# A change to a kernel

A Trainium2 kernel in raw Bass. Each change is traced through the code before it is run; then its result is given, and at the end why.

## The inputs

The reference program's inputs, by name, type and shape:

~~~text
x: float32 [32, 56, 56, 512]
L0_conv_w1: float32 [8, 64, 16]
L0_conv_b1: float32 [128]
L0_conv_bn1_g: float32 [128]
L0_conv_bn1_b: float32 [128]
L0_conv_bn1_m: float32 [128]
L0_conv_bn1_v: float32 [128]
L0_conv_dw_w: float32 [3, 3, 1, 128]
L0_conv_dw_b: float32 [128]
L0_conv_bn2_g: float32 [128]
L0_conv_bn2_b: float32 [128]
L0_conv_bn2_m: float32 [128]
L0_conv_bn2_v: float32 [128]
L0_conv_bn3_g: float32 [128]
L0_conv_bn3_b: float32 [128]
L0_conv_bn3_m: float32 [128]
L0_conv_bn3_v: float32 [128]
L0_conv_w2: float32 [8, 16, 64]
L0_conv_b2: float32 [512]
L0_conv_bn4_g: float32 [512]
L0_conv_bn4_b: float32 [512]
L0_conv_bn4_m: float32 [512]
L0_conv_bn4_v: float32 [512]
L1_conv_w1: float32 [8, 64, 16]
L1_conv_b1: float32 [128]
L1_conv_bn1_g: float32 [128]
L1_conv_bn1_b: float32 [128]
L1_conv_bn1_m: float32 [128]
L1_conv_bn1_v: float32 [128]
L1_conv_dw_w: float32 [3, 3, 1, 128]
L1_conv_dw_b: float32 [128]
L1_conv_bn2_g: float32 [128]
L1_conv_bn2_b: float32 [128]
L1_conv_bn2_m: float32 [128]
L1_conv_bn2_v: float32 [128]
L1_conv_bn3_g: float32 [128]
L1_conv_bn3_b: float32 [128]
L1_conv_bn3_m: float32 [128]
L1_conv_bn3_v: float32 [128]
L1_conv_w2: float32 [8, 16, 64]
L1_conv_b2: float32 [512]
L1_conv_bn4_g: float32 [512]
L1_conv_bn4_b: float32 [512]
L1_conv_bn4_m: float32 [512]
L1_conv_bn4_v: float32 [512]
~~~

## The kernel

This version passes the check below.

~~~python
from contextlib import ExitStack
import numpy as np
import concourse.bass as bass
from concourse import mybir
ALU = mybir.AluOpType
ACT = mybir.ActivationFunctionType
F32 = mybir.dt.float32
F32R = mybir.dt.float32r
LAYERS = 2
IMAGES, H, W, C = 32, 56, 56, 512
GROUPS = 8
HID = C // 4
EPS = 1e-3
P = 128
UNITS = 4
ROWS = H // UNITS
TILE = 2 * W
TILES = ROWS // 2
UPIX = ROWS * W
PARTS = ((0, 4), (4, 3))
CHUNKS = C // P
PW, PH = W + 2, H + 2
TOTAL = IMAGES * UNITS
LAG_DW0, LAG_MID, LAG_DW1, LAG_OUT = 1, 2, 4, 6
PEELED = -(-LAG_OUT // UNITS)
BN = 3 + CHUNKS
NBN = LAYERS * BN
TAPS = 9
COLS = 5 * NBN + LAYERS * TAPS
ROWLEN = LAYERS * (HID + C)
def conv_stack_kernel(nc, x, cols, gamma_row, var_row, w1, w2, masks, ident, out):
    x_v = x.rearrange("n (u t r) w c -> (n u) (r w) t c", u=UNITS, t=TILES)
    out_v = out.rearrange("n (u t r) w c -> (n u) (r w) t c", u=UNITS, t=TILES)
    with ExitStack() as ctx:
        def sb(name, shape, dt=F32):
            return ctx.enter_context(nc.sbuf_tensor(name, shape, dt))
        def sem(name):
            return ctx.enter_context(nc.semaphore(name))
        x_sb = sb("x_sb", [TILE, UNITS, TILES, C])
        xt_sb = sb("xt_sb", [P, CHUNKS, UPIX])
        h_sb = [sb(f"h{n}_sb", [P, PH, PW]) for n in range(LAYERS)]
        acc_sb = [sb(f"acc{n}_sb", [P, ROWS, W]) for n in range(LAYERS)]
        q_hi = [sb(f"q{n}_hi", [P, n + 1, UPIX], F32R) for n in range(LAYERS)]
        q_lo = [sb(f"q{n}_lo", [P, n + 1, UPIX], F32R) for n in range(LAYERS)]
        mid_sb = sb("mid_sb", [P, UNITS, CHUNKS, UPIX])
        out_sb = sb("out_sb", [P, 2, TILES, C])
        ident_sb = sb("ident_sb", [P, P])
        cols_sb = sb("cols_sb", [P, COLS])
        w1_sb = sb("w1_sb", [P, LAYERS, CHUNKS, HID // CHUNKS])
        w2_hi = sb("w2_hi", [P, LAYERS, C], F32R)
        w2_lo = sb("w2_lo", [P, LAYERS, C], F32R)
        scale_c = sb("scale_c", [P, NBN])
        shift_c = sb("shift_c", [P, NBN])
        tmp_c = sb("tmp_c", [P, NBN])
        taps_sb = sb("taps_sb", [P, LAYERS, TAPS])
        beta_sb = sb("beta_sb", [P, LAYERS])
        bias4_sb = sb("bias4_sb", [P, LAYERS, CHUNKS])
        scratch = out_sb[:, :, :, :].rearrange("p s t c -> p (s t c)")
        place = [0]
        def carve(n):
            place[0] += n
            return scratch[:, place[0] - n:place[0]]
        var_all, gamma_all, root_all, inv_all = (carve(NBN + ROWLEN) for _ in range(4))
        w2_in, masks_in = carve(LAYERS * C // GROUPS), carve(GROUPS)
        w2_f = carve(C)
        w1_f = carve(LAYERS * HID)
        scale_r = inv_all[:, NBN:]
        ps = ctx.enter_context(nc.psum_tensor("ps", [P, 8, 512], F32))
        x_loaded = [[sem(f"x_loaded_{u}_{part}") for part in range(2)] for u in range(UNITS)]
        params_loaded = sem("params_loaded")
        prep = sem("prep")
        roots = sem("roots")
        bias_sums = sem("bias_sums")
        w2_placed = sem("w2_placed")
        w2_split = sem("w2_split")
        borders = sem("borders")
        blocks = sem("blocks")
        t0_filled = sem("t0_filled")
        xt_ready = sem("xt_ready")
        c1_filled = [sem(f"c1_{n}_filled") for n in range(LAYERS)]
        h_ready = [sem(f"h{n}_ready") for n in range(LAYERS)]
        taps_done = [sem(f"taps{n}_done") for n in range(LAYERS)]
        qh_ready = [sem(f"q{n}_hi_ready") for n in range(LAYERS)]
        ql_ready = [sem(f"q{n}_lo_ready") for n in range(LAYERS)]
        mid_filled = sem("mid_filled")
        mid_ready = sem("mid_ready")
        mid_biased = sem("mid_biased")
        o_filled = sem("o_filled")
        o_ready = sem("o_ready")
        stored = [[sem(f"stored_{s}_{part}") for part in range(2)] for s in range(2)]
        PREP_STEPS = 64
        def span(part):
            first, n = PARTS[part]
            return first * TILE, (first + n) * TILE
        def active(s, lag):
            return not isinstance(s, int) or 0 <= s - lag < TOTAL
        def run_steps(eng, step, last):
            for s in range(PEELED * UNITS):
                step(s, s % UNITS, s // UNITS)
            with_tail = (last - TOTAL) // UNITS if last < TOTAL else 0
            end = IMAGES + with_tail
            with eng.Fori(PEELED, end) as i:
                for u in range(UNITS):
                    step(UNITS * i + u, u, i)
            for s in range(end * UNITS, TOTAL + LAG_OUT):
                step(s, s % UNITS, s // UNITS)
        block = ctx.enter_context(nc.Block())
        @block.sync
        def _(sp):
            def load(v, u):
                for part, (t, n) in enumerate(PARTS):
                    sp.dma_start(x_sb[:, u, t:t + n, :], x_v[v][:, t:t + n, :]).then_inc(x_loaded[u][part], 16)
            sp.dma_start(ident_sb[:, :], ident).then_inc(params_loaded, 16)
            load(0, 0)
            sp.dma_start(cols_sb[:, :], cols).then_inc(params_loaded, 16)
            sp.dma_start(var_all[:, NBN:], var_row.partition_broadcast(P)).then_inc(params_loaded, 16)
            sp.dma_start(gamma_all[:, NBN:], gamma_row.partition_broadcast(P)).then_inc(params_loaded, 16)
            sp.dma_start(w2_in, w2).then_inc(params_loaded, 16)
            sp.dma_start(masks_in, masks).then_inc(params_loaded, 16)
            sp.wait_ge(blocks, 1)
            half = P // 2
            w1_f4 = w1_f.rearrange("p (l c m) -> p l c m", l=LAYERS, c=CHUNKS)
            for l in range(LAYERS):
                for t in range(2):
                    src = w1[l].rearrange("(c t) k d -> t k c d", t=2)[t]
                    sp.dma_start(w1_f4[half * t:half * (t + 1), l, :, 16 * t:16 * (t + 1)], src)\
                      .then_inc(params_loaded, 16)
            load(1, 1)
            def store(z, s, u, part):
                sp.wait_ge(o_ready, TILES * z + PARTS[part][0] + PARTS[part][1])
                t, n = PARTS[part]
                sp.dma_start(out_v[z][:, t:t + n, :], out_sb[0:TILE, s, t:t + n, :]).then_inc(stored[s][part], 16)
            def step(s, u, i):
                if active(s, LAG_OUT):
                    store(s - LAG_OUT, u % 2, u, 0)
                if active(s, -2):
                    if active(s, LAG_MID):
                        sp.wait_ge(mid_filled, 8 * (s - LAG_MID + 1))
                    load(s + 2, (u + 2) % UNITS)
                if active(s, LAG_OUT):
                    store(s - LAG_OUT, u % 2, u, 1)
            run_steps(sp, step, TOTAL - UNITS)
            for s in range(2):
                for part in range(2):
                    sp.wait_ge(stored[s][part], 16 * (TOTAL // 2))
        @block.gpsimd
        def _(pool):
            w1_zero = w1_f
            nc.gpsimd.memset(w1_zero, 0.0).then_inc(blocks, 1)
            for n in range(LAYERS):
                nc.gpsimd.memset(h_sb[n][:, :, :], 0.0).then_inc(borders, 1)
        @block.tensor
        def _(pe):
            pe.wait_ge(params_loaded, 16 * (6 + 2 * LAYERS))
            def bias_matmuls():
                for l in range(LAYERS):
                    pe.wait_ge(prep, PREP_STEPS + 2 * l + 1)
                    for c in range(CHUNKS):
                        mm = pe.matmul(ps[:, 4 + l, c:c + 1], w2_f[:, P * c:P * (c + 1)], beta_sb[:, l:l + 1],
                                       start=True, stop=True, skip_group_check=True)
                    mm.then_inc(bias_sums, 1)
            def transpose_item(s, u, i, j):
                part, cp = divmod(j, 2)
                if cp == 0:
                    pe.wait_ge(x_loaded[u][part], 16 * (i + 1))
                if j >= 2:
                    pe.wait_ge(xt_ready, 4 * s + j - 1)
                elif active(s, LAG_MID + 1):
                    pe.wait_ge(mid_ready, 8 * (s - LAG_MID - 1) + 2 * (j + 3))
                elif active(s, 1):
                    pe.wait_ge(xt_ready, 4 * (s - 1) + j + 3)
                first, n = PARTS[part]
                for k in range(2):
                    c = 2 * cp + k
                    for t in range(n):
                        tr = pe.transpose(ps[:, 2 * (j % 2) + k, TILE * t:TILE * (t + 1)],
                                          x_sb[:, u, first + t, P * c:P * (c + 1)], ident_sb[0:TILE, 0:TILE])
                tr.then_inc(t0_filled, 1)
            def conv1(n, v, part, src, ready, per_part, bank_free):
                pe.wait_ge(ready, 2 * per_part * v + per_part * (part + 1))
                if bank_free is not None:
                    pe.wait_ge(bank_free[0], bank_free[1] + part + 1)
                a, b = span(part)
                for c in range(CHUNKS):
                    mm = pe.matmul(ps[32 * c:32 * (c + 1), 6 + part, 0:b - a], w1_sb[:, n, c, :],
                                   src[:, c, a:b], start=True, stop=True)
                mm.then_inc(c1_filled[n], 1)
            def conv1_mid(s, u, part, lag):
                w = s - lag
                if active(s, lag - LAG_MID):
                    free = (h_ready[0], 2 * (s - lag + LAG_MID))
                else:
                    free = (h_ready[1], 2 * (w - 1))
                conv1(1, w, part, mid_sb[:, (u - lag) % UNITS, :, :], mid_ready, 4, free)
            def mid_item(s, u, j):
                w = s - LAG_MID
                uw = (u - LAG_MID) % UNITS
                part, cp = divmod(j, 2)
                if j == 0:
                    pe.wait_ge(ql_ready[0], w + 1)
                if j >= 2:
                    pe.wait_ge(mid_ready, 8 * w + 2 * (j - 1))
                elif active(s, 0):
                    pe.wait_ge(xt_ready, 4 * s + j + 3)
                else:
                    pe.wait_ge(mid_ready, 8 * (w - 1) + 2 * (j + 3))
                a, b = span(part)
                first, n = PARTS[part]
                for k in range(2):
                    c = 2 * cp + k
                    bank = 2 * (j % 2) + k
                    for m, (wt, q) in enumerate(((w2_hi, q_hi[0]), (w2_lo, q_hi[0]), (w2_hi, q_lo[0]))):
                        pe.matmul(ps[:, bank, 0:b - a], wt[:, 0, P * c:P * (c + 1)], q[:, 0, a:b],
                                  start=(m == 0), stop=(m == 2))
                    for t in range(n):
                        tr = pe.matmul(ps[:, bank, TILE * t:TILE * (t + 1)],
                                       x_sb[:, uw, first + t, P * c:P * (c + 1)], ident_sb[0:TILE, 0:TILE],
                                       start=False, stop=True, is_transpose=True, skip_group_check=True)
                    tr.then_inc(mid_filled, 1)
            def out_tile(s, u, t):
                z = s - LAG_OUT
                uz = (u - LAG_OUT) % UNITS
                bank = 4 + (u + t) % 2
                if t == 0:
                    pe.wait_ge(ql_ready[1], z + 1)
                    pe.wait_ge(mid_biased, 4 * (z + 1))
                if not isinstance(z, int) or z > 0 or t >= 2:
                    pe.wait_ge(o_ready, TILES * z + t - 1)
                cut = slice(TILE * t, TILE * (t + 1))
                for m, (q, wt) in enumerate(((q_hi[1], w2_hi), (q_hi[1], w2_lo), (q_lo[1], w2_hi))):
                    pe.matmul(ps[0:TILE, bank, :], q[:, uz % 2, cut], wt[:, 1, :], start=(m == 0), stop=(m == 2))
                for c in range(CHUNKS):
                    tr = pe.matmul(ps[0:TILE, bank, P * c:P * (c + 1)], mid_sb[:, uz, c, cut], ident_sb[:, :],
                                   start=False, stop=True, is_transpose=True, skip_group_check=True)
                tr.then_inc(o_filled, 1)
            def step(s, u, i):
                here, mid, late = active(s, 0), active(s, LAG_MID), active(s, LAG_OUT)
                for j in range(4):
                    if here:
                        transpose_item(s, u, i, j)
                    if j == 0 and active(s, LAG_MID + 1):
                        conv1_mid(s, u, 1, LAG_MID + 1)
                    if late:
                        out_tile(s, u, j)
                if late:
                    out_tile(s, u, 4)
                if here:
                    if active(s, LAG_MID + 1):
                        free = (h_ready[1], 2 * (s - LAG_MID - 1))
                    else:
                        free = (h_ready[0], 2 * (s - 1)) if active(s, 1) else None
                    for part in range(2):
                        conv1(0, s, part, xt_sb, xt_ready, 2, free)
                if mid:
                    mid_item(s, u, 0)
                    mid_item(s, u, 1)
                if late:
                    out_tile(s, u, 5)
                    out_tile(s, u, 6)
                if mid:
                    mid_item(s, u, 2)
                    conv1_mid(s, u, 0, LAG_MID)
                    mid_item(s, u, 3)
            pe.wait_ge(prep, PREP_STEPS)
            bias_matmuls()
            pe.wait_ge(prep, PREP_STEPS + 2 * LAYERS)
            run_steps(pe, step, TOTAL)
        @block.scalar
        def _(act):
            act.wait_ge(prep, 2)
            nc.scalar.activation(root_all, inv_all, ACT.Sqrt).then_inc(roots, 1)
            act.wait_ge(prep, PREP_STEPS + 2 * LAYERS)
            act.wait_ge(borders, LAYERS)
            def x_item(s, j):
                part, cp = divmod(j, 2)
                act.wait_ge(t0_filled, 4 * s + j + 1)
                if cp == 0 and active(s, 1):
                    act.wait_ge(c1_filled[0], 2 * (s - 1) + part + 1)
                a, b = span(part)
                pair = 2 * (j % 2)
                nc.scalar.copy(xt_sb[:, 2 * cp:2 * cp + 2, a:b], ps[:, pair:pair + 2, 0:b - a]).then_inc(xt_ready, 1)
            def h_part(n, v, uv, part, old):
                act.wait_ge(c1_filled[n], 2 * v + part + 1)
                if old:
                    act.wait_ge(taps_done[n], TAPS * (v - 2))
                a, b = span(part)
                r0 = 1 + ROWS * uv + a // W
                nc.scalar.activation(
                    h_sb[n][:, r0:r0 + (b - a) // W, 1:1 + W],
                    ps[:, 6 + part, 0:b - a].rearrange("p (r w) -> p r w", w=W),
                    ACT.Relu, bias=shift_c[:, BN * n:BN * n + 1]).then_inc(h_ready[n], 1)
            def h1_part(s, u, part, lag):
                h_part(1, s - lag, (u - lag) % UNITS, part, active(s, lag + 3))
            def mid_item(s, u, j):
                w = s - LAG_MID
                uw = (u - LAG_MID) % UNITS
                part, cp = divmod(j, 2)
                if cp == 0 and active(s, LAG_OUT):
                    act.wait_ge(o_filled, TILES * (w - 4) + PARTS[part][0] + PARTS[part][1])
                a, b = span(part)
                for k in range(2):
                    c = 2 * cp + k
                    act.wait_ge(mid_filled, 8 * w + 2 * j + k + 1)
                    nc.scalar.activation(mid_sb[:, uw, c, a:b], ps[:, 2 * (j % 2) + k, 0:b - a], ACT.Relu,
                                         bias=bias4_sb[:, 0, c:c + 1]).then_inc(mid_ready, 1)
            def add_bias(s, u, c):
                w = s - LAG_MID - 1
                uw = (u - LAG_MID - 1) % UNITS
                if c == 0:
                    act.wait_ge(c1_filled[1], 2 * w + 2)
                    act.wait_ge(mid_ready, 8 * w + 8)
                nc.scalar.activation(mid_sb[:, uw, c, :], mid_sb[:, uw, c, :], ACT.Identity,
                                     bias=bias4_sb[:, 1, c:c + 1]).then_inc(mid_biased, 1)
            def q_high(n, y, uy, slot_read):
                act.wait_ge(taps_done[n], TAPS * (y + 1))
                if slot_read is not None:
                    act.wait_ge(*slot_read)
                nc.scalar.copy(q_hi[n][:, uy % (n + 1), :], acc_sb[n][:, :, :].rearrange("p r w -> p (r w)")).then_inc(qh_ready[n], 1)
            def out_tile(s, u, t):
                z = s - LAG_OUT
                slot = u % 2
                act.wait_ge(o_filled, TILES * z + t + 1)
                for part in range(2):
                    if t == PARTS[part][0] and active(s, LAG_OUT + 2):
                        act.wait_ge(stored[slot][part], stores_before(s, u) * 16)
                nc.scalar.activation(out_sb[0:TILE, slot, t, :], ps[0:TILE, 4 + (u + t) % 2, :], ACT.Relu)\
                  .then_inc(o_ready, 1)
            def stores_before(s, u):
                if isinstance(s, int):
                    return (s - LAG_OUT) // 2
                return image[0] * (UNITS // 2) + (u - LAG_OUT) // 2
            image = [None]
            def step(s, u, i):
                image[0] = i
                here, mid, late = active(s, 0), active(s, LAG_MID), active(s, LAG_OUT)
                for j in range(4):
                    if here:
                        x_item(s, j)
                    if j == 0 and active(s, LAG_MID + 1):
                        h1_part(s, u, 1, LAG_MID + 1)
                    if late:
                        out_tile(s, u, j)
                    if j == 1 and active(s, 1 + LAG_DW0):
                        y = s - 1 - LAG_DW0
                        q_high(0, y, (u - 1 - LAG_DW0) % UNITS,
                               (mid_filled, 8 * y) if active(s, 2 + LAG_DW0) else None)
                    if j == 3 and active(s, 1 + LAG_DW1):
                        y = s - 1 - LAG_DW1
                        q_high(1, y, (u - 1 - LAG_DW1) % UNITS,
                               (o_filled, TILES * (y - 1)) if active(s, 3 + LAG_DW1) else None)
                if late:
                    out_tile(s, u, 4)
                if here:
                    for part in range(2):
                        h_part(0, s, u, part, active(s, 3))
                if active(s, LAG_MID + 1):
                    add_bias(s, u, 0)
                    add_bias(s, u, 1)
                if mid:
                    mid_item(s, u, 0)
                    mid_item(s, u, 1)
                if late:
                    out_tile(s, u, 5)
                    out_tile(s, u, 6)
                if mid:
                    mid_item(s, u, 2)
                    h1_part(s, u, 0, LAG_MID)
                    mid_item(s, u, 3)
                if active(s, LAG_MID + 1):
                    add_bias(s, u, 2)
                    add_bias(s, u, 3)
            run_steps(act, step, TOTAL)
        @block.vector
        def _(dve):
            done = [0]
            def then(ins):
                done[0] += 1
                ins.then_inc(prep, 1)
                dve.wait_ge(prep, done[0])
            dve.wait_ge(params_loaded, 16 * (6 + 2 * LAYERS))
            nc.vector.tensor_copy(gamma_all[:, 0:NBN], cols_sb[:, NBN:2 * NBN])
            nc.vector.tensor_scalar(var_all[:, 0:NBN], cols_sb[:, 0:NBN], EPS, None, ALU.add)
            then(nc.vector.tensor_scalar(var_all[:, NBN:], var_all[:, NBN:], EPS, None, ALU.add))
            then(nc.vector.reciprocal(inv_all, var_all))
            dve.wait_ge(roots, 1)
            then(nc.vector.reciprocal(var_all, root_all))
            then(nc.vector.tensor_tensor(var_all, var_all, inv_all, ALU.mult))
            then(nc.vector.tensor_tensor(root_all, root_all, var_all, ALU.add))
            then(nc.vector.scalar_tensor_tensor(out=inv_all, in0=root_all, scalar=0.5, in1=gamma_all,
                                                op0=ALU.mult, op1=ALU.mult))
            nc.vector.tensor_copy(scale_c[:, :], inv_all[:, 0:NBN])
            then(nc.vector.tensor_tensor(tmp_c[:, :], cols_sb[:, 4 * NBN:5 * NBN], cols_sb[:, 2 * NBN:3 * NBN],
                                         ALU.subtract))
            then(nc.vector.tensor_tensor(tmp_c[:, :], tmp_c[:, :], scale_c[:, :], ALU.mult))
            then(nc.vector.tensor_tensor(shift_c[:, :], tmp_c[:, :], cols_sb[:, 3 * NBN:4 * NBN], ALU.add))
            for l in range(LAYERS):
                b2, b3 = BN * l + 1, BN * l + 2
                raw = cols_sb[:, 5 * NBN + TAPS * l:5 * NBN + TAPS * (l + 1)]
                nc.vector.tensor_scalar(taps_sb[:, l, :], raw, scale_c[:, b2:b2 + 1], scale_c[:, b3:b3 + 1],
                                        ALU.mult, ALU.mult)
                nc.vector.tensor_scalar(beta_sb[:, l:l + 1], shift_c[:, b2:b2 + 1], scale_c[:, b3:b3 + 1],
                                        shift_c[:, b3:b3 + 1], ALU.mult, ALU.add)
                then(nc.vector.tensor_tensor(
                    w1_sb[:, l, :, :].rearrange("p c m -> p (c m)"), w1_f[:, HID * l:HID * (l + 1)],
                    scale_r[:, HID * l:HID * (l + 1)], ALU.mult))
            nc.vector.tensor_copy(tmp_c[:, 0:1], tmp_c[:, 1:2]).then_inc(prep, PREP_STEPS - done[0])
            done[0] = PREP_STEPS
            dve.wait_ge(prep, done[0])
            per = C // GROUPS
            for l in range(LAYERS):
                if l:
                    dve.wait_ge(bias_sums, l)
                src = w2_in[:, per * l:per * (l + 1)]
                for g in range(GROUPS):
                    last = nc.vector.tensor_scalar(w2_f[:, per * g:per * (g + 1)], src, masks_in[:, g:g + 1], None,
                                                   ALU.mult)
                last.then_inc(w2_placed, 1)
                dve.wait_ge(w2_placed, l + 1)
                r0 = LAYERS * HID + C * l
                nc.vector.tensor_tensor(w2_f, w2_f, scale_r[:, r0:r0 + C], ALU.mult).then_inc(prep, 1)
                dve.wait_ge(prep, PREP_STEPS + 2 * l + 1)
                nc.vector.tensor_copy(w2_hi[:, l, :], w2_f).then_inc(w2_split, 1)
                dve.wait_ge(w2_split, l + 1)
                nc.vector.tensor_tensor(w2_lo[:, l, :], w2_f, w2_hi[:, l, :].bitcast(F32), ALU.subtract)
                dve.wait_ge(bias_sums, l + 1)
                nc.vector.tensor_tensor(bias4_sb[:, l, :], ps[:, 4 + l, 0:CHUNKS],
                                        shift_c[:, BN * l + 3:BN * (l + 1)], ALU.add).then_inc(prep, 1)
                dve.wait_ge(prep, PREP_STEPS + 2 * l + 2)
            def tap(n, y, uy, k):
                dy, dx = divmod(k, 3)
                window = h_sb[n][:, ROWS * uy + dy:ROWS * uy + dy + ROWS, dx:dx + W]
                w = taps_sb[:, n, k:k + 1]
                if k == 0:
                    if not isinstance(y, int) or y > 0:
                        dve.wait_ge(ql_ready[n], y)
                    ins = nc.vector.tensor_scalar(acc_sb[n][:, :, :], window, w, None, ALU.mult)
                else:
                    dve.wait_ge(taps_done[n], TAPS * y + k)
                    ins = nc.vector.scalar_tensor_tensor(out=acc_sb[n][:, :, :], in0=window, scalar=w,
                                                         in1=acc_sb[n][:, :, :], op0=ALU.mult, op1=ALU.add)
                ins.then_inc(taps_done[n], 1)
            def q_low(n, y, uy):
                dve.wait_ge(qh_ready[n], y + 1)
                nc.vector.tensor_tensor(q_lo[n][:, uy % (n + 1), :], acc_sb[n][:, :, :].rearrange("p r w -> p (r w)"),
                                        q_hi[n][:, uy % (n + 1), :].bitcast(F32), ALU.subtract).then_inc(ql_ready[n], 1)
            def step(s, u, i):
                on = [active(s, LAG_DW0), active(s, LAG_DW1)]
                ys = [s - LAG_DW0, s - LAG_DW1]
                us = [(u - LAG_DW0) % UNITS, (u - LAG_DW1) % UNITS]
                for n in range(LAYERS):
                    if on[n]:
                        more = 1 if us[n] < UNITS - 1 else 0
                        dve.wait_ge(h_ready[n], 2 * (ys[n] + 1) + more)
                for k in range(TAPS):
                    for n in range(LAYERS):
                        if on[n]:
                            tap(n, ys[n], us[n], k)
                for n in range(LAYERS):
                    if on[n]:
                        q_low(n, ys[n], us[n])
            run_steps(dve, step, TOTAL)
_BNS = [(1, "b1"), (2, "dw_b"), (3, None), (4, "b2")]
def _hidden(v):
    return v.reshape(HID // GROUPS, GROUPS, *v.shape[1:]).swapaxes(0, 1).reshape(v.shape)
def _columns(inputs, what):
    cols = []
    for l in range(LAYERS):
        for n, conv_bias in _BNS:
            name = what or conv_bias
            if what:
                v = np.asarray(inputs[f"L{l}_conv_bn{n}_{what}"])
            elif conv_bias:
                v = np.asarray(inputs[f"L{l}_conv_{conv_bias}"])
            else:
                v = np.zeros(HID, np.float32)
            if n in (2, 3):
                v = _hidden(v)
            cols += list(v.reshape(-1, P))
    return cols
def kernel(**inputs):
    import concourse.bacc as bacc
    from concourse.bass_utils import run_bass_kernel_spmd
    cols = [c for what in ("v", "g", "m", "b", None) for c in _columns(inputs, what)]
    for l in range(LAYERS):
        cols += list(_hidden(np.asarray(inputs[f"L{l}_conv_dw_w"]).reshape(TAPS, HID).T).T)
    rows = {w: np.concatenate([np.asarray(inputs[f"L{l}_conv_bn{n}_{w}"]) for n in (1, 4) for l in range(LAYERS)])
            for w in "gv"}
    w2 = np.concatenate([_hidden(np.asarray(inputs[f"L{l}_conv_w2"]).reshape(HID, C // GROUPS))
                         for l in range(LAYERS)], axis=1)
    group = _hidden(np.arange(HID) // (HID // GROUPS))
    arrays = {
        "x": np.ascontiguousarray(inputs["x"]),
        "cols": np.ascontiguousarray(np.stack(cols, axis=1)),
        "gamma_row": rows["g"],
        "var_row": rows["v"],
        "w1": np.stack([np.asarray(inputs[f"L{l}_conv_w1"]) for l in range(LAYERS)]),
        "w2": np.ascontiguousarray(w2),
        "masks": (group[:, None] == np.arange(GROUPS)).astype(np.float32),
        "ident": np.eye(P, dtype=np.float32),
    }
    nc = bacc.Bacc("TRN2", target_bir_lowering=False, num_devices=1)
    aps = [nc.dram_tensor(n, a.shape, mybir.dt.from_np(a.dtype), kind="ExternalInput").ap() for n, a in arrays.items()]
    out = nc.dram_tensor("out", (IMAGES, H, W, C), F32, kind="ExternalOutput").ap()
    conv_stack_kernel(nc, *aps, out)
    r = run_bass_kernel_spmd(nc, [arrays], core_ids=[0])
    return r.results[0]["out"]
~~~

## The check

Each version is built for the chip and then run in the instruction-level simulator with its race detector on. The run must end, and the outputs must be finite and agree with the reference within bounds. A version can fail by a data race, a semaphore race, a deadlock, NaN or inf, wrong values, a read of memory that it has not written, or a refusal by the build. The simulator fills memory that was never written with NaN and refuses most reads of bytes that still belong to an earlier tile.

## Change 1, to the kernel above

~~~diff
--- before.py
+++ after.py
@@ -23,7 +23,10 @@
 TOTAL = IMAGES * UNITS
 LAG_DW0, LAG_MID, LAG_DW1, LAG_OUT = 1, 2, 4, 6
 PEELED = -(-LAG_OUT // UNITS)
-BN = 3 + CHUNKS
+HALVES = 2
+HROWS = HID // HALVES
+HALF_C = C // HALVES
+BN = 3 + CHUNKS + 2
 NBN = LAYERS * BN
 TAPS = 9
 COLS = 5 * NBN + LAYERS * TAPS
@@ -39,9 +42,9 @@
         x_sb = sb("x_sb", [TILE, UNITS, TILES, C])
         xt_sb = sb("xt_sb", [P, CHUNKS, UPIX])
         h_sb = [sb(f"h{n}_sb", [P, PH, PW]) for n in range(LAYERS)]
-        acc_sb = [sb(f"acc{n}_sb", [P, ROWS, W]) for n in range(LAYERS)]
-        q_hi = [sb(f"q{n}_hi", [P, n + 1, UPIX], F32R) for n in range(LAYERS)]
-        q_lo = [sb(f"q{n}_lo", [P, n + 1, UPIX], F32R) for n in range(LAYERS)]
+        acc_sb = [sb(f"acc{n}_sb", [P, 2, ROWS, W]) for n in range(LAYERS)]
+        q_hi = [sb(f"q{n}_hi", [P, UPIX], F32R) for n in range(LAYERS)]
+        stack = [sb(f"stack{n}", [P, n + 1, HALVES, UPIX], F32R) for n in range(LAYERS)]
         mid_sb = sb("mid_sb", [P, UNITS, CHUNKS, UPIX])
         out_sb = sb("out_sb", [P, 2, TILES, C])
         ident_sb = sb("ident_sb", [P, P])
@@ -61,7 +64,7 @@
             place[0] += n
             return scratch[:, place[0] - n:place[0]]
         var_all, gamma_all, root_all, inv_all = (carve(NBN + ROWLEN) for _ in range(4))
-        w2_in, masks_in = carve(LAYERS * C // GROUPS), carve(GROUPS)
+        w2_in, masks_in = carve(LAYERS * HALVES * C // GROUPS), carve(GROUPS // HALVES)
         w2_f = carve(C)
         w1_f = carve(LAYERS * HID)
         scale_r = inv_all[:, NBN:]
@@ -79,15 +82,23 @@
         xt_ready = sem("xt_ready")
         c1_filled = [sem(f"c1_{n}_filled") for n in range(LAYERS)]
         h_ready = [sem(f"h{n}_ready") for n in range(LAYERS)]
+        tap0_done = sem("tap0_done")
         taps_done = [sem(f"taps{n}_done") for n in range(LAYERS)]
         qh_ready = [sem(f"q{n}_hi_ready") for n in range(LAYERS)]
         ql_ready = [sem(f"q{n}_lo_ready") for n in range(LAYERS)]
+        stacked = [[sem(f"stacked{n}_{k}") for k in range(n + 1)] for n in range(LAYERS)]
         mid_filled = sem("mid_filled")
         mid_ready = sem("mid_ready")
         mid_biased = sem("mid_biased")
         o_filled = sem("o_filled")
         o_ready = sem("o_ready")
         stored = [[sem(f"stored_{s}_{part}") for part in range(2)] for s in range(2)]
+        STACKED = 16 * 2 * HALVES
+        def stacked_wait(eng, n, v, u):
+            if n == 0:
+                eng.wait_ge(stacked[0][0], STACKED * (v + 1))
+            else:
+                eng.wait_ge(stacked[1][u % 2], STACKED * (v // 2 + 1))
         PREP_STEPS = 64
         def span(part):
             first, n = PARTS[part]
@@ -130,15 +141,32 @@
                 sp.wait_ge(o_ready, TILES * z + PARTS[part][0] + PARTS[part][1])
                 t, n = PARTS[part]
                 sp.dma_start(out_v[z][:, t:t + n, :], out_sb[0:TILE, s, t:t + n, :]).then_inc(stored[s][part], 16)
+            def stack_halves(n, y, uy, read):
+                if read is not None:
+                    sp.wait_ge(*read)
+                slot = uy % (n + 1)
+                low = acc_sb[n][:, uy % 2, :, :].rearrange("p r w -> p (r w)")
+                for k, (ready, src) in enumerate(((qh_ready[n], q_hi[n][:, :].bitcast(F32)), (ql_ready[n], low))):
+                    sp.wait_ge(ready, y + 1)
+                    for h in range(HALVES):
+                        sp.dma_start(stack[n][HROWS * k:HROWS * (k + 1), slot, h, :].bitcast(F32), src[h::HALVES, :])\
+                          .then_inc(stacked[n][slot], 16)
             def step(s, u, i):
                 if active(s, LAG_OUT):
                     store(s - LAG_OUT, u % 2, u, 0)
+                    store(s - LAG_OUT, u % 2, u, 1)
+                if active(s, LAG_DW0):
+                    y = s - LAG_DW0
+                    stack_halves(0, y, (u - LAG_DW0) % UNITS,
+                                 (mid_filled, 8 * y) if active(s, LAG_DW0 + 1) else None)
+                if active(s, LAG_DW1):
+                    y = s - LAG_DW1
+                    stack_halves(1, y, (u - LAG_DW1) % UNITS,
+                                 (o_filled, TILES * (y - 1)) if active(s, LAG_DW1 + 2) else None)
                 if active(s, -2):
                     if active(s, LAG_MID):
                         sp.wait_ge(mid_filled, 8 * (s - LAG_MID + 1))
                     load(s + 2, (u + 2) % UNITS)
-                if active(s, LAG_OUT):
-                    store(s - LAG_OUT, u % 2, u, 1)
             run_steps(sp, step, TOTAL - UNITS)
             for s in range(2):
                 for part in range(2):
@@ -156,7 +184,9 @@
                 for l in range(LAYERS):
                     pe.wait_ge(prep, PREP_STEPS + 2 * l + 1)
                     for c in range(CHUNKS):
-                        mm = pe.matmul(ps[:, 4 + l, c:c + 1], w2_f[:, P * c:P * (c + 1)], beta_sb[:, l:l + 1],
+                        h = HROWS * (P * c // HALF_C)
+                        mm = pe.matmul(ps[:, 4 + l, c:c + 1], w2_f[h:h + HROWS, P * c:P * (c + 1)],
+                                       beta_sb[h:h + HROWS, l:l + 1],
                                        start=True, stop=True, skip_group_check=True)
                     mm.then_inc(bias_sums, 1)
             def transpose_item(s, u, i, j):
@@ -197,7 +227,7 @@
                 uw = (u - LAG_MID) % UNITS
                 part, cp = divmod(j, 2)
                 if j == 0:
-                    pe.wait_ge(ql_ready[0], w + 1)
+                    stacked_wait(pe, 0, w, uw)
                 if j >= 2:
                     pe.wait_ge(mid_ready, 8 * w + 2 * (j - 1))
                 elif active(s, 0):
@@ -209,9 +239,9 @@
                 for k in range(2):
                     c = 2 * cp + k
                     bank = 2 * (j % 2) + k
-                    for m, (wt, q) in enumerate(((w2_hi, q_hi[0]), (w2_lo, q_hi[0]), (w2_hi, q_lo[0]))):
-                        pe.matmul(ps[:, bank, 0:b - a], wt[:, 0, P * c:P * (c + 1)], q[:, 0, a:b],
-                                  start=(m == 0), stop=(m == 2))
+                    for wt in (w2_hi, w2_lo):
+                        pe.matmul(ps[:, bank, 0:b - a], wt[:, 0, P * c:P * (c + 1)],
+                                  stack[0][:, 0, P * c // HALF_C, a:b], start=(wt is w2_hi), stop=(wt is w2_lo))
                     for t in range(n):
                         tr = pe.matmul(ps[:, bank, TILE * t:TILE * (t + 1)],
                                        x_sb[:, uw, first + t, P * c:P * (c + 1)], ident_sb[0:TILE, 0:TILE],
@@ -222,13 +252,16 @@
                 uz = (u - LAG_OUT) % UNITS
                 bank = 4 + (u + t) % 2
                 if t == 0:
-                    pe.wait_ge(ql_ready[1], z + 1)
+                    stacked_wait(pe, 1, z, uz)
                     pe.wait_ge(mid_biased, 4 * (z + 1))
                 if not isinstance(z, int) or z > 0 or t >= 2:
                     pe.wait_ge(o_ready, TILES * z + t - 1)
                 cut = slice(TILE * t, TILE * (t + 1))
-                for m, (q, wt) in enumerate(((q_hi[1], w2_hi), (q_hi[1], w2_lo), (q_lo[1], w2_hi))):
-                    pe.matmul(ps[0:TILE, bank, :], q[:, uz % 2, cut], wt[:, 1, :], start=(m == 0), stop=(m == 2))
+                for h in range(HALVES):
+                    cols_h = slice(HALF_C * h, HALF_C * (h + 1))
+                    for wt in (w2_hi, w2_lo):
+                        pe.matmul(ps[0:TILE, bank, cols_h], stack[1][:, uz % 2, h, cut], wt[:, 1, cols_h],
+                                  start=(h == 0 and wt is w2_hi), stop=(wt is w2_lo), skip_group_check=True)
                 for c in range(CHUNKS):
                     tr = pe.matmul(ps[0:TILE, bank, P * c:P * (c + 1)], mid_sb[:, uz, c, cut], ident_sb[:, :],
                                    start=False, stop=True, is_transpose=True, skip_group_check=True)
@@ -282,7 +315,7 @@
             def h_part(n, v, uv, part, old):
                 act.wait_ge(c1_filled[n], 2 * v + part + 1)
                 if old:
-                    act.wait_ge(taps_done[n], TAPS * (v - 2))
+                    act.wait_ge(taps_done[n], (TAPS - 1 + n) * (v - 2))
                 a, b = span(part)
                 r0 = 1 + ROWS * uv + a // W
                 nc.scalar.activation(
@@ -311,11 +344,18 @@
                     act.wait_ge(mid_ready, 8 * w + 8)
                 nc.scalar.activation(mid_sb[:, uw, c, :], mid_sb[:, uw, c, :], ACT.Identity,
                                      bias=bias4_sb[:, 1, c:c + 1]).then_inc(mid_biased, 1)
-            def q_high(n, y, uy, slot_read):
-                act.wait_ge(taps_done[n], TAPS * (y + 1))
-                if slot_read is not None:
-                    act.wait_ge(*slot_read)
-                nc.scalar.copy(q_hi[n][:, uy % (n + 1), :], acc_sb[n][:, :, :].rearrange("p r w -> p (r w)")).then_inc(qh_ready[n], 1)
+            def q_high(n, y, uy, old):
+                act.wait_ge(taps_done[n], (TAPS - 1 + n) * (y + 1))
+                if old:
+                    stacked_wait(act, n, y - 1, uy - 1)
+                nc.scalar.copy(q_hi[n][:, :], acc_sb[n][:, uy % 2, :, :].rearrange("p r w -> p (r w)"))\
+                  .then_inc(qh_ready[n], 1)
+            def tap0(y, uy, old):
+                act.wait_ge(h_ready[0], 2 * (y + 1))
+                if old:
+                    stacked_wait(act, 0, y - 2, uy)
+                nc.scalar.activation(acc_sb[0][:, uy % 2, :, :], h_sb[0][:, ROWS * uy:ROWS * (uy + 1), 0:W], ACT.Copy,
+                                     scale=taps_sb[:, 0, 0:1]).then_inc(tap0_done, 1)
             def out_tile(s, u, t):
                 z = s - LAG_OUT
                 slot = u % 2
@@ -342,17 +382,16 @@
                         out_tile(s, u, j)
                     if j == 1 and active(s, 1 + LAG_DW0):
                         y = s - 1 - LAG_DW0
-                        q_high(0, y, (u - 1 - LAG_DW0) % UNITS,
-                               (mid_filled, 8 * y) if active(s, 2 + LAG_DW0) else None)
+                        q_high(0, y, (u - 1 - LAG_DW0) % UNITS, active(s, 2 + LAG_DW0))
                     if j == 3 and active(s, 1 + LAG_DW1):
                         y = s - 1 - LAG_DW1
-                        q_high(1, y, (u - 1 - LAG_DW1) % UNITS,
-                               (o_filled, TILES * (y - 1)) if active(s, 3 + LAG_DW1) else None)
+                        q_high(1, y, (u - 1 - LAG_DW1) % UNITS, active(s, 2 + LAG_DW1))
                 if late:
                     out_tile(s, u, 4)
                 if here:
                     for part in range(2):
                         h_part(0, s, u, part, active(s, 3))
+                    tap0(s, u, active(s, 2))
                 if active(s, LAG_MID + 1):
                     add_bias(s, u, 0)
                     add_bias(s, u, 1)
@@ -395,11 +434,12 @@
             then(nc.vector.tensor_tensor(shift_c[:, :], tmp_c[:, :], cols_sb[:, 3 * NBN:4 * NBN], ALU.add))
             for l in range(LAYERS):
                 b2, b3 = BN * l + 1, BN * l + 2
+                s2, s3 = BN * l + BN - 2, BN * l + BN - 1
                 raw = cols_sb[:, 5 * NBN + TAPS * l:5 * NBN + TAPS * (l + 1)]
                 nc.vector.tensor_scalar(taps_sb[:, l, :], raw, scale_c[:, b2:b2 + 1], scale_c[:, b3:b3 + 1],
                                         ALU.mult, ALU.mult)
-                nc.vector.tensor_scalar(beta_sb[:, l:l + 1], shift_c[:, b2:b2 + 1], scale_c[:, b3:b3 + 1],
-                                        shift_c[:, b3:b3 + 1], ALU.mult, ALU.add)
+                nc.vector.tensor_scalar(beta_sb[:, l:l + 1], shift_c[:, s2:s2 + 1], scale_c[:, s3:s3 + 1],
+                                        shift_c[:, s3:s3 + 1], ALU.mult, ALU.add)
                 then(nc.vector.tensor_tensor(
                     w1_sb[:, l, :, :].rearrange("p c m -> p (c m)"), w1_f[:, HID * l:HID * (l + 1)],
                     scale_r[:, HID * l:HID * (l + 1)], ALU.mult))
@@ -410,9 +450,10 @@
             for l in range(LAYERS):
                 if l:
                     dve.wait_ge(bias_sums, l)
-                src = w2_in[:, per * l:per * (l + 1)]
                 for g in range(GROUPS):
-                    last = nc.vector.tensor_scalar(w2_f[:, per * g:per * (g + 1)], src, masks_in[:, g:g + 1], None,
+                    h, k = divmod(g, GROUPS // HALVES)
+                    src = w2_in[:, per * (HALVES * l + h):per * (HALVES * l + h + 1)]
+                    last = nc.vector.tensor_scalar(w2_f[:, per * g:per * (g + 1)], src, masks_in[:, k:k + 1], None,
                                                    ALU.mult)
                 last.then_inc(w2_placed, 1)
                 dve.wait_ge(w2_placed, l + 1)
@@ -424,58 +465,63 @@
                 nc.vector.tensor_tensor(w2_lo[:, l, :], w2_f, w2_hi[:, l, :].bitcast(F32), ALU.subtract)
                 dve.wait_ge(bias_sums, l + 1)
                 nc.vector.tensor_tensor(bias4_sb[:, l, :], ps[:, 4 + l, 0:CHUNKS],
-                                        shift_c[:, BN * l + 3:BN * (l + 1)], ALU.add).then_inc(prep, 1)
+                                        shift_c[:, BN * l + 3:BN * l + 3 + CHUNKS], ALU.add).then_inc(prep, 1)
                 dve.wait_ge(prep, PREP_STEPS + 2 * l + 2)
-            def tap(n, y, uy, k):
+            def tap(n, y, uy, k, old):
                 dy, dx = divmod(k, 3)
                 window = h_sb[n][:, ROWS * uy + dy:ROWS * uy + dy + ROWS, dx:dx + W]
                 w = taps_sb[:, n, k:k + 1]
+                total = acc_sb[n][:, uy % 2, :, :]
                 if k == 0:
-                    if not isinstance(y, int) or y > 0:
-                        dve.wait_ge(ql_ready[n], y)
-                    ins = nc.vector.tensor_scalar(acc_sb[n][:, :, :], window, w, None, ALU.mult)
+                    if old:
+                        stacked_wait(dve, n, y - 2, uy)
+                    ins = nc.vector.tensor_scalar(total, window, w, None, ALU.mult)
                 else:
-                    dve.wait_ge(taps_done[n], TAPS * y + k)
-                    ins = nc.vector.scalar_tensor_tensor(out=acc_sb[n][:, :, :], in0=window, scalar=w,
-                                                         in1=acc_sb[n][:, :, :], op0=ALU.mult, op1=ALU.add)
+                    if n == 0 and k == 1:
+                        dve.wait_ge(tap0_done, y + 1)
+                    else:
+                        dve.wait_ge(taps_done[n], (TAPS - 1 + n) * y + k - 1 + n)
+                    ins = nc.vector.scalar_tensor_tensor(out=total, in0=window, scalar=w, in1=total,
+                                                         op0=ALU.mult, op1=ALU.add)
                 ins.then_inc(taps_done[n], 1)
             def q_low(n, y, uy):
                 dve.wait_ge(qh_ready[n], y + 1)
-                nc.vector.tensor_tensor(q_lo[n][:, uy % (n + 1), :], acc_sb[n][:, :, :].rearrange("p r w -> p (r w)"),
-                                        q_hi[n][:, uy % (n + 1), :].bitcast(F32), ALU.subtract).then_inc(ql_ready[n], 1)
+                total = acc_sb[n][:, uy % 2, :, :].rearrange("p r w -> p (r w)")
+                nc.vector.tensor_tensor(total.bitcast(F32R), total, q_hi[n][:, :].bitcast(F32), ALU.subtract)\
+                  .then_inc(ql_ready[n], 1)
             def step(s, u, i):
                 on = [active(s, LAG_DW0), active(s, LAG_DW1)]
                 ys = [s - LAG_DW0, s - LAG_DW1]
                 us = [(u - LAG_DW0) % UNITS, (u - LAG_DW1) % UNITS]
-                for n in range(LAYERS):
-                    if on[n]:
-                        more = 1 if us[n] < UNITS - 1 else 0
-                        dve.wait_ge(h_ready[n], 2 * (ys[n] + 1) + more)
+                below = [1 if v < UNITS - 1 else 0 for v in us]
                 for k in range(TAPS):
                     for n in range(LAYERS):
-                        if on[n]:
-                            tap(n, ys[n], us[n], k)
+                        if on[n] and k == 0:
+                            dve.wait_ge(h_ready[n], 2 * (ys[n] + 1))
+                        if on[n] and k == TAPS - 3:
+                            dve.wait_ge(h_ready[n], 2 * (ys[n] + 1) + below[n])
+                        if on[n] and not (n == 0 and k == 0):
+                            tap(n, ys[n], us[n], k, active(s, (LAG_DW0, LAG_DW1)[n] + 2))
                 for n in range(LAYERS):
                     if on[n]:
                         q_low(n, ys[n], us[n])
             run_steps(dve, step, TOTAL)
 _BNS = [(1, "b1"), (2, "dw_b"), (3, None), (4, "b2")]
+PER_GROUP = HID // GROUPS
+def _halves(v):
+    return v.reshape(GROUPS, HALVES, PER_GROUP // HALVES, *v.shape[1:]).swapaxes(1, 2).reshape(v.shape)
 def _hidden(v):
-    return v.reshape(HID // GROUPS, GROUPS, *v.shape[1:]).swapaxes(0, 1).reshape(v.shape)
+    return v.reshape(HALVES, PER_GROUP // HALVES, GROUPS, *v.shape[1:]).swapaxes(0, 2).reshape(v.shape)
+def _stacked(v):
+    return v.reshape(HALVES, PER_GROUP // HALVES, GROUPS, *v.shape[1:]).swapaxes(1, 2).reshape(v.shape)
 def _columns(inputs, what):
     cols = []
     for l in range(LAYERS):
+        v = {}
         for n, conv_bias in _BNS:
-            name = what or conv_bias
-            if what:
-                v = np.asarray(inputs[f"L{l}_conv_bn{n}_{what}"])
-            elif conv_bias:
-                v = np.asarray(inputs[f"L{l}_conv_{conv_bias}"])
-            else:
-                v = np.zeros(HID, np.float32)
-            if n in (2, 3):
-                v = _hidden(v)
-            cols += list(v.reshape(-1, P))
+            name = f"bn{n}_{what}" if what else conv_bias
+            v[n] = np.asarray(inputs[f"L{l}_conv_{name}"]) if name else np.zeros(HID, np.float32)
+        cols += [_halves(v[1]), _hidden(v[2]), _hidden(v[3]), *v[4].reshape(-1, P), _stacked(v[2]), _stacked(v[3])]
     return cols
 def kernel(**inputs):
     import concourse.bacc as bacc
@@ -483,22 +529,26 @@
     cols = [c for what in ("v", "g", "m", "b", None) for c in _columns(inputs, what)]
     for l in range(LAYERS):
         cols += list(_hidden(np.asarray(inputs[f"L{l}_conv_dw_w"]).reshape(TAPS, HID).T).T)
-    rows = {w: np.concatenate([np.asarray(inputs[f"L{l}_conv_bn{n}_{w}"]) for n in (1, 4) for l in range(LAYERS)])
+    rows = {w: np.concatenate([_halves(np.asarray(inputs[f"L{l}_conv_bn1_{w}"])) for l in range(LAYERS)]
+                              + [np.asarray(inputs[f"L{l}_conv_bn4_{w}"]) for l in range(LAYERS)])
             for w in "gv"}
-    w2 = np.concatenate([_hidden(np.asarray(inputs[f"L{l}_conv_w2"]).reshape(HID, C // GROUPS))
-                         for l in range(LAYERS)], axis=1)
-    group = _hidden(np.arange(HID) // (HID // GROUPS))
+    w1 = np.stack([np.asarray(inputs[f"L{l}_conv_w1"]) for l in range(LAYERS)])
+    w1 = w1.reshape(LAYERS, GROUPS, C // GROUPS, HALVES, -1).swapaxes(3, 4).reshape(w1.shape)
+    w2 = [_stacked(np.asarray(inputs[f"L{l}_conv_w2"]).reshape(HID, C // GROUPS))[HROWS * h:HROWS * (h + 1)]
+          for l in range(LAYERS) for h in range(HALVES)]
+    w2 = np.tile(np.concatenate(w2, axis=1), (2, 1))
+    group = _stacked(np.arange(HID) // PER_GROUP) % (GROUPS // HALVES)
     arrays = {
         "x": np.ascontiguousarray(inputs["x"]),
         "cols": np.ascontiguousarray(np.stack(cols, axis=1)),
         "gamma_row": rows["g"],
         "var_row": rows["v"],
-        "w1": np.stack([np.asarray(inputs[f"L{l}_conv_w1"]) for l in range(LAYERS)]),
+        "w1": np.ascontiguousarray(w1),
         "w2": np.ascontiguousarray(w2),
-        "masks": (group[:, None] == np.arange(GROUPS)).astype(np.float32),
+        "masks": (group[:, None] == np.arange(GROUPS // HALVES)).astype(np.float32),
         "ident": np.eye(P, dtype=np.float32),
     }
-    nc = bacc.Bacc("TRN2", target_bir_lowering=False, num_devices=1)
+    nc = bacc.Bacc("TRN2", target_bir_lowering=False, num_devices=1, dynamic_dma_scratch_size=1024)
     aps = [nc.dram_tensor(n, a.shape, mybir.dt.from_np(a.dtype), kind="ExternalInput").ap() for n, a in arrays.items()]
     out = nc.dram_tensor("out", (IMAGES, H, W, C), F32, kind="ExternalOutput").ap()
     conv_stack_kernel(nc, *aps, out)
~~~

### Trace

1. Diff, in order.
- `BN` 7→9, so NBN=18 and COLS=108; HALVES, HROWS=64 and HALF_C=256 are new.
- `acc_sb` gets two slots, `q_hi` one, and `q_lo` becomes `stack`.
- `w2_in` is carved at 256, masks at 4.
- New semaphores are `tap0_done` and `stacked` (64 per unit).
- SP: `stack_halves` added, second store moved up.
- PE: half-row bias matmuls, stacked matmuls, new waits.
- ACT: `q_high` waits, `tap0`.
- DVE: new prep columns, 8 taps for layer 0, split `h_ready` waits, in-place `q_low`.
- Host: new channel orders; DMA scratch 1024.

2. Does SBUF still fit? Bytes per partition: x 57344, xt 12544, h 26912, acc 12544, q_hi 6272, stack 6272+12544, mid 50176, out 28672, ident 512, cols 432, w1 1024, w2 8192, scale/shift/tmp 216, taps 72, beta 8, bias4 32. The sum is 223768. The limit is 229376 less 1024 of scratch, about 228,200. The margin of about 4,400 also covers small padding. The carve is 4*1298+256+4+512+256=6220, within the 7168 of `out_sb`.

3. Channel order. conv1 output position is (g,b,a), where the original in-group channel is j=8a+b. The shuffled index is 8j+g=64a+8b+g. `_hidden` reshapes (a,b,g) and swaps 0 and 2, giving (g,b,a), a match. `src[h::HALVES]` takes a=h in order (g,b), and `_stacked` gives (a,g,b), a match. The w2 group of that index is 4a+b//2, so half a feeds columns 256a to 256a+255. Masks use the group modulo 4, w2 is tiled onto both 64-row halves, and `w2_in` is indexed by 2l+h, as the host concatenates it. The w1 swap and the gamma and var rows use (g,b,a) as well.

4. Columns: three, then four chunks, then two stacked, 9 in all; s2=BN*l+7 and s3=BN*l+8 hit the stacked ones. `bias4_sb` reads 3..6. Bias matmuls for c=2,3 read rows 64..127 of `w2_f`, the copy of the half-1 rows, against beta rows 64..127 of half 1. The arithmetic is right.

5. Those bias matmuls use row tiles 0 and 64, back to back, into one bank (4+l). Is this a bank conflict? The Trainium skill's PSUM page says two TensorE writes from different row tiles may not be in one bank at the same time. It also says matmuls start and complete in program order, though tiles overlap. No wait lies between c=1 and c=2. This is a real exposure on silicon; whether the simulator models it is not shown. It stays open.

6. PSUM bits in `out_tile`: `start` is set only for h=0 with w2_hi. It clears the whole bank over the four quadrants that 112 rows touch. The h=1, w2_hi matmul then finds clear bits and overwrites columns 256..511, and w2_lo adds. Mid items start on w2_hi and add w2_lo. With K holding hi rows 0..63 and lo rows 64..127, the products sum to (hi+lo)(w_hi+w_lo).

7. Stack DMAs. Each unit issues 4, so 64 increments. Could unit y's increments satisfy a wait for y-1? For layer 0, SP first waits `mid_filled` 8y, so PE finished mid y-1, which itself waited 64y. For layer 1, `o_filled` 7(y-1) means out y-2 finished, and that waited for the same slot's total. Only full totals are waited for. The same waits order the overwrite of `stack` after PE's reads. Source and destination are both F32 through bitcast, so HWDGE performs no cast; the partition step is in dim 0.

8. `q_hi`, now single: `q_high(y)` waits for stack y-1, whose low DMAs waited `ql_ready`, so both the DMA and `q_low` have read it. At uy=0 the slot is (-1)%2=1, correct. `acc` slot y%2: `tap0(y)` on ACT and tap 0 of layer 1 on DVE wait for stack y-2, hence for `q_high`, `q_low` and the DMA reads. `q_low` in place starts after `qh_ready`.

9. Tap counts. Layer 0: k=1 waits `tap0_done` y+1; k=2 waits 8y+1; k=8 waits 8y+7; the final value is 8(y+1). Layer 1 waits 9y+k as before. `h_part(0,v)` waits 8(v-2), covering taps through v-3, and their k=1 had waited for tap0. The overwritten rows were last read by v-3. Windows with dy 0 and 1 end at row 14u+14, the unit's own; dy=2 reaches 14u+15, guarded by the extra `h_ready` at k=6.

10. Deadlock, middle trip s. SP step s-1 stores s-7 after ACT step s-1, waits `mid_filled` 8(s-2) from PE step s-1, then needs `q_high(0,s-2)` at ACT step s, j=1. ACT reaches it using x unit s, loaded at SP step s-2. Layer 1 unit s-5 needs ACT step s, j=3, after out tiles z=s-6, whose stack SP issued at step s-2. Then load s+1 goes out before PE step s+1. `tap0(s)` waits for stack s-2, already reachable. PE `mid_item(s,0)` needs the same stack. No cycle.

11. First trips: SP step 0 loads unit 2; SP step 1 waits for `q_high(0,0)` in ACT step 2, which uses unit 2; it then loads unit 3. Last: SP's tail from 124 stacks layer 0 unit 127 at s=128 and layer 1 at s=131; `q_high(1,127)` is at s=132, inside the range to 133. The `old` conditions start at y=2 for acc slots and y=1 for `q_hi`.

12. `v // 2` in `stacked_wait` meets a loop expression, while `stores_before` avoided such a division. Does it build? The printed lines do not say; a power-of-two division of a nonnegative expression is plausible. Similarly, the matmul reads F32R `stack` bytes that DMA wrote through an F32 view; the bytes were rounded by `q_high` and `q_low`, but a producer check cannot be seen. ACT Copy with a [P,1] scale is an ordinary scale operand.

13. Weighing: ordering, counts, layout and space close. Open risks are the row-tile bias matmuls (B), then symbolic division or an F32R check (H). The riskiest new access is `tap0` writing a reused `acc` slot, closed by `stacked_wait(act, 0, y - 2, uy)`. A pass is expected.

Verdict before the run: it passes the check (chance of passing: 74 in 100).

### Result

The version failed with a data race.

~~~text
PsumBankConflict: PSUM bank conflict (core 0): PE WRITE(ps) and the earlier PE WRITE(ps) both use PSUM bank 4, partitions 0-31, and nothing orders them: the earlier instruction is PE instruction #2 and engine PE is only synchronized with PE instructions through #0. PSUM collision: two Tensor Engine matmuls from different row tiles (stationary operands at SBUF partitions 0 and 64, tiling mode 64x128) write the same PSUM bank quadrant (partitions 0-127 and 0-127) without ordering. The PE array runs different row tiles of one tiling mode concurrently; on trn2 this is NRT error 1004 (PSUM_COLLISION) at 4 or more fp32 columns per matmul and silently wrong sums at 1-2 columns.
Prior Instruction I-536 :  PE Matmult out=[dt.float32@ps_set+2049:[[4096, 128], [1, 1]]] in=[dt.float32@beta_sb_set:[[2, 64], [1, 1]], dt.float32@out_sb_set+5580:[[7168, 64], [1, 128]]] start_tensor_calc=True stop_tensor_calc=True tile_size=(64, 128) tile_position=(0, 0) 
Current Instruction I-537 :  PE Matmult out=[dt.float32@ps_set+2050:[[4096, 128], [1, 1]]] in=[dt.float32@beta_sb_set+128:[[2, 64], [1, 1]], dt.float32@out_sb_set+464460:[[7168, 64], [1, 128]]] start_tensor_calc=True stop_tensor_calc=True tile_size=(64, 128) tile_position=(64, 0) 
~~~

## Trying a fix

Step 5 found this and left it open: the message's tiles (0, 0) and (64, 0), writing ps columns 1 and 2 of bank 4, are c=1 and c=2 of `bias_matmuls`. The repair can order the second half after c=1; a completion count does, keeping the half-row matmuls.

~~~diff
--- before.py
+++ after.py
@@ -189,4 +189,7 @@
                                        beta_sb[h:h + HROWS, l:l + 1],
                                        start=True, stop=True, skip_group_check=True)
+                        if c == CHUNKS // 2 - 1:
+                            mm.then_inc(bias_sums, 1)
+                            pe.wait_ge(bias_sums, 2 * l + 1)
                     mm.then_inc(bias_sums, 1)
             def transpose_item(s, u, i, j):
@@ -450,5 +453,5 @@
             for l in range(LAYERS):
                 if l:
-                    dve.wait_ge(bias_sums, l)
+                    dve.wait_ge(bias_sums, 2 * l)
                 for g in range(GROUPS):
                     h, k = divmod(g, GROUPS // HALVES)
@@ -464,5 +467,5 @@
                 dve.wait_ge(w2_split, l + 1)
                 nc.vector.tensor_tensor(w2_lo[:, l, :], w2_f, w2_hi[:, l, :].bitcast(F32), ALU.subtract)
-                dve.wait_ge(bias_sums, l + 1)
+                dve.wait_ge(bias_sums, 2 * l + 2)
                 nc.vector.tensor_tensor(bias4_sb[:, l, :], ps[:, 4 + l, 0:CHUNKS],
                                         shift_c[:, BN * l + 3:BN * l + 3 + CHUNKS], ALU.add).then_inc(prep, 1)
~~~

PE waits for c=1 to complete before c=2 changes row tile, so the two writes into bank 4+l are ordered. Each layer now adds 2 to `bias_sums`; DVE waits for 2 and 4 before reading the sums, and for 2 before overwriting `w2_f`. No space is added. The run stopped in preparation, so a fault in the stacked DMAs or the loop counts could still be hidden, though steps 7 to 11 hold on recounting. Chance of passing: 83 in 100.

The patched version passed the check.

The pass confirms that a counted wait between c=1 and c=2, with the DVE counts raised to match, is enough for the check. The patch cures the fault and keeps the half-row matmuls, and the overlap of row tiles that it removes is the one in the shared bank. The printed code shows no other pair of row tiles to mend, and the patched version was not run on a chip.

## Why change 1 failed

The deciding rule stands in the Trainium skill's PSUM page: matmuls of different row tiles may not access one bank at the same time, and software has to keep them apart. Before the change, each bias matmul used all 128 rows, hence a single row tile, and that protected the bank.

A chip is exposed too. At one fp32 column per matmul, the page reports silently wrong sums from such collisions. This kernel was not run on a chip.

The trace in hindsight. Step 5 reached the exact pair and then left it open with "whether the simulator models it is not shown". Step 13 listed it first among the open risks, yet called the `tap0` write the riskiest new access and forecast a pass. Its "ordering, counts, layout and space close" is false for ordering, since nothing ordered c=2 after c=1. Step 5's "a real exposure on silicon" was right: the program order that it cites does not remove the hazard, and the same page leaves the synchronisation of row tiles to software.

The slices `w2_f[h:h + HROWS, ...]` with the unchanged `ps[:, 4 + l, c:c + 1]`, and no wait inside the c loop, were enough to forecast the failure. Step 4's "The arithmetic is right" holds for layout and does not settle order. The byte sum of step 2 recounts to 223768. The doubts of step 12 did not come up: the patched version leaves those lines alone and passes.

To carry over. When a change splits the contraction of matmuls over different row tiles, check that two matmuls from different row tiles of one tiling mode with no wait or explicit drain between them do not write the same quadrant of one PSUM bank. TensorE program order does not close this case, even for one-column outputs.
